# A change to a kernel

A Trainium2 kernel in raw Bass. Each change is traced through the code before it is run; then its result is given, and at the end why.

## The inputs

From the reference program:

~~~python
kernel_name = 'mk_vit_tower_d1_tok_img1024_r4_2910c6'
~~~

The reference program's inputs, by name, type and shape:

~~~text
x: float32 [32, 512, 256, 4]
L0_tok_weight: float32 [256, 4]
L0_tok_weighted_sum: float32 [256, 256]
L0_attn_Wq: float32 [256, 256]
L0_attn_bq: float32 [256]
L0_attn_Wk: float32 [256, 256]
L0_attn_bk: float32 [256]
L0_attn_Wv: float32 [256, 256]
L0_attn_bv: float32 [256]
L0_attn_Wo: float32 [256, 256]
L0_attn_bo: float32 [256]
L0_attn_Wpk: float32 [256, 256]
L0_attn_bpk: float32 [256]
L0_attn_Wpq: float32 [256, 256]
L0_attn_bpq: float32 [256]
L0_attn_rel_emb: float32 [128, 256]
L0_attn_ln_g: float32 [256]
L0_attn_ln_b: float32 [256]
L0_ffn_router_w: float32 [256, 8]
L0_ffn_router_b: float32 [8]
L0_ffn_w1: float32 [8, 256, 1024]
L0_ffn_b1: float32 [8, 1024]
L0_ffn_w2: float32 [8, 1024, 256]
L0_ffn_b2: float32 [8, 256]
~~~

## The kernel

This version passes the check below. Parts that the changes do not touch are left out, as marked.

~~~python
from contextlib import ExitStack
import numpy as np
import concourse.bass as bass
from concourse import mybir
F32 = mybir.dt.float32
BF16 = mybir.dt.bfloat16
I32 = mybir.dt.int32
U32 = mybir.dt.uint32
ALU = mybir.AluOpType
ACT = mybir.ActivationFunctionType
AX = mybir.AxisListType
P = 128
S = 512
H = 256
ND = 4
NH = 16
HD = H // NH
QT = S // P
HC = H // P
SPAN = 64
NP = 2 * SPAN
DFF = 1024
NE = 8
TOPK = 512
FC = DFF // P
CT = TOPK // P
EPS = 1e-5
# ... lines 28 to 39 stand in the diff
ST = SLOTS * HD
PLAIN = 3
# ... lines 42 to 49 stand in the diff
NG = NH // GH
NS = NH // SH
VROW = HD + 1
CROW = 32
XG = H + NE
BITS = 30
def after(eng, sem, count):
    if not isinstance(count, int) or count > 0:
        eng.wait_ge(sem, count)
def settled(eng, sem, count, passed):
    after(eng, sem, count)
    if not isinstance(count, int):
        eng.sem_inc(passed, 1)
def peeled(eng, steps, body):
    body(0, steps == 1)
    if steps > 2:
        with eng.Fori(1, steps - 1, 1) as i:
# ... lines 67 to 69 left out
def build(nc, io, B):
    T = B * S
    NT = T // P
    with ExitStack() as top:
        def sem(name):
            return top.enter_context(nc.semaphore(name))
        def dram(name, shape, dt=F32):
            return nc.dram_tensor(name, shape, dt).ap()
        passed = sem("passed")
# ... lines 79 to 84 left out
        d_skew = dram("d_skew", (RING, P, PITCH))
# ... lines 86 to 90 left out
        with ExitStack() as ctx:
            project(nc, io, B, ctx, sem, passed, d_tab, d_plain, d_stack, d_kterm, d_v, d_h)
        with ExitStack() as ctx:
            attend(nc, io, B, ctx, sem, passed, d_tab, d_plain, d_stack, d_kterm, d_v, d_skew, d_ctx)
        with ExitStack() as ctx:
            scores = ctx.enter_context(nc.sbuf_tensor("scores", [P, NE, NT], F32))
            with ExitStack() as inner:
                output(nc, io, B, inner, sem, passed, scores, d_h, d_ctx, d_share, d_xg)
# ... lines 99 to 101 left out
            w_in = [sem(f"e_w_in{u}") for u in range(2)]
# ... lines 103 to 106 left out
            with ExitStack() as inner:
                choose(nc, io, NT, inner, sem, passed, scores, chosen, d_scores, d_floor, load_expert)
            with ExitStack() as inner:
                experts(nc, io, T, inner, sem, passed, chosen, d_xg, w1, w2, b2, w_in, load_expert)
def project(nc, io, B, ctx, sem, passed, d_tab, d_plain, d_stack, d_kterm, d_v, d_h):
    def sb(name, shape, dt=F32):
        return ctx.enter_context(nc.sbuf_tensor("p_" + name, shape, dt))
    def ps(name, shape):
        return ctx.enter_context(nc.psum_tensor("p_ps_" + name, shape, F32))
    mix = sb("mix", [P, ND * HC, H])
    ident = sb("ident", [P, P])
# ... lines 118 to 125 left out
    x_in = [sem(f"p_x_in{u}") for u in range(2)]
    with ExitStack() as tctx:
        def tsb(name, shape, dt=F32):
            return tctx.enter_context(nc.sbuf_tensor("t_" + name, shape, dt))
        def tps(name, shape):
            return tctx.enter_context(nc.psum_tensor("t_ps_" + name, shape, F32))
# ... lines 132 to 138 left out
        ends = tsb("ends", [P, 2])
# ... lines 140 to 149 left out
        t_turn = tps("turn", [P, S])
# ... lines 151 to 153 left out
        t_low = tps("low", [2 * NH, 2 * TW])
        t_in, t_const, t_dve, t_pe, t_pool, t_out = (
            sem("t_" + n) for n in ("in", "const", "dve", "pe", "pool", "out"))
# ... lines 157 to 172 left out
        with nc.Block() as block:
# ... lines 174 to 248 left out
            def _(pe):
# ... lines 250 to 260 left out
                for w in range(2):
                    for c in range(HC):
                        of = pos[:, w, c * P:(c + 1) * P]
# ... lines 264 to 291 left out
    m_t = ps("m_t", [2 * NH, S])
# ... lines 293 to 304 left out
    with nc.Block() as block:
# ... lines 306 to 334 left out
        def _(pe):
# ... lines 336 to 345 left out
            def turn(n):
                after(pe, xn_done, n + 1)
                after(pe, turnA, n)
                after(pe, turnD, n)
                for c in range(HC):
                    for t in range(QT):
                        mm = pe.transpose(m_turn[:, c, t * P:(t + 1) * P], xn[:, t, c * P:(c + 1) * P], ident[:])
                    mm.then_inc(turn_done, 1)
# ... lines 354 to 369 left out
            def project_v(n):
                for half in range(2):
                    after(pe, v_kept, 2 * n + half)
                    for t in range(2):
                        at = (2 * half + t) * P
# ... lines 375 to 397 left out
        def _(act):
            def keep_h(n, i, u, half):
# ... lines 400 to 403 left out
                nc.scalar.activation(h_sb[:, u, 2 * half:2 * half + 2], m_h[:, 2 * half:2 * half + 2],
                                     ACT.Identity).then_inc(h_kept, 1)
            def keep_turned(n):
                after(act, turn_done, HC * n + 1)
                nc.scalar.activation(xnT[:, 0], m_turn[:, 0], ACT.Identity).then_inc(turnA, 1)
            def keep_qk(n, i, u, m):
# ... lines 410 to 417 left out
                if m < HC:
                    nc.scalar.activation(full_q[:, c], src, ACT.Identity, bias=qk_bias[:, 0, c:c + 1])
                    ins = nc.scalar.activation(part_q[:, u, 0, c], src, ACT.Identity,
                                               bias=qk_bias[:, 0, c:c + 1])
                else:
                    for out in (full_k[:, c], part_k[:, u, 0, c]):
                        nc.scalar.activation(out[:, 0:S], src, ACT.Identity, bias=qk_bias[:, 2, c:c + 1])
                        ins = nc.scalar.activation(out[:, S:], src[:, 0:KW - S], ACT.Identity,
                                                   bias=qk_bias[:, 3, c:c + 1])
                ins.then_inc(qk_kept, 1)
            def keep_terms(n):
# ... lines 429 to 432 left out
                nc.scalar.activation(part_t[:, 0], m_t[:], ACT.Identity, bias=kterm_bias[:]).then_inc(t_kept, 1)
# ... lines 434 to 451 left out
        def _(pool):
# ... lines 453 to 456 left out
            def lower(n, u, m):
                c = m % HC
                after(pool, qk_kept, CH * n + m + 1)
                after(pool, parts_done, (CH + 1) * (n - 1) + m + 1 if not isinstance(n, int) or n else 0)
                left, full, part = ((rest_q[:, c], full_q[:, c], part_q[:, u, 0, c]) if m < HC else
                                    (rest_k[:, c], full_k[:, c], part_k[:, u, 0, c]))
                nc.gpsimd.tensor_tensor(left, full, part, ALU.subtract).then_inc(low_done, 1)
            def batch(n, u, more):
# ... lines 465 to 469 left out
                nc.gpsimd.tensor_tensor(full_t[:], full_t[:], part_t[:, 0], ALU.subtract).then_inc(low_done, 1)
# ... lines 471 to 476 left out
        def _(dve):
# ... lines 478 to 494 left out
            def keep_turned(n):
                after(dve, turn_done, HC * n + 2)
                nc.vector.tensor_copy(xnT[:, 1], m_turn[:, 1]).then_inc(turnD, 1)
            def keep_v(n, half):
# ... lines 499 to 501 left out
                nc.vector.tensor_tensor(
# ... lines 503 to 505 left out
                    ALU.add).then_inc(v_kept, 1)
            def split(n, u, m):
                c = m % HC
                after(dve, low_done, (CH + 1) * n + m + 1)
                if m < HC:
                    a, mid, low = rest_q[:, c], part_q[:, u, 1, c], part_q[:, u, 2, c]
                elif m < CH:
                    a, mid, low = rest_k[:, c], part_k[:, u, 1, c], part_k[:, u, 2, c]
                else:
                    a, mid, low = full_t[:], part_t[:, 1], part_t[:, 2]
                nc.vector.tensor_copy(mid, a).then_inc(mid_done, 1)
                after(dve, mid_done, (CH + 1) * n + m + 1)
                nc.vector.tensor_tensor(low, a, mid, ALU.subtract).then_inc(parts_done, 1)
            def batch(n, u, more):
# ... lines 520 to 531 left out
                keep_v(n, 1)
                split(n, u, 3)
                split(n, u, CH)
            dve.wait_ge(v_const, 1)
            moments_of(0, 0, 0)
            moments_of(0, 0, 1)
            spread_of(0)
            norm(0, 0)
            def body(i, last):
                batch(2 * i, 0, True)
                batch(2 * i + 1, 1, not last)
            peeled(dve, pairs, body)
# ... lines 544 to 562 stand in the diff
    m_tab = ps("m_tab", [P, 2, 2, TW])
# ... lines 564 to 588 stand in the diff
    def early(b, hh, lag):
        return isinstance(b, int) and b == 0 and hh < lag
    with nc.Block() as block:
        @block.sync
        def _(sp):
            sp.dma_start(ident[:], io["ident"]).then_inc(const_in, 16)
            sp.dma_start(past[:], io["past"]).then_inc(const_in, 16)
            for w in range(2):
                for j in range(SLOTS):
                    part = (SIDE_B if w == 0 else SIDE_A)[j]
                    sp.dma_start(tabs[j * HD:(j + 1) * HD, w],
                                 d_tab[w, part].rearrange("(h d) x -> d h x", d=HD)).then_inc(const_in, 16)
            sp.wait_ge(zeroed_p, 2)
            sp.dma_start(tabs[ST + 3:, 1], d_plain).then_inc(const_in, 16)
            def load_stack(b, g):
                u = g % SR
                for j in range(SLOTS):
                    sp.dma_start(stack[j * HD:(j + 1) * HD, u],
                                 d_stack[b, j, g * SH * HD:(g + 1) * SH * HD].rearrange("(h d) x -> d h x", d=HD)
                                 ).then_inc(stack_in[u], 16)
                sp.dma_start(stack[ST:ST + 3, u, :, S:], d_kterm[b, :, g * SH:(g + 1) * SH]
                             ).then_inc(stack_in[u], 16)
            def load_values(b, half):
                sp.dma_start(values[:, half],
# ... lines 613 to 651 stand in the diff
                for hh in range(NH):
                    n = NH * b + hh
                    if not (last and hh + NEXT >= NH):
                        m = hh + NEXT
                        read_tables(n + NEXT, b + m // NH, m % NH)
                    if hh % SH == 0:
                        g = hh // SH + SR - 1
                        if not (last and g >= NS):
# ... lines 660 to 666 stand in the diff
                    if hh == NH // 2 + TURN + GH and not last:
                        settled(sp, pv_done, n - TURN - GH, passed)
                        load_values(b + 1, 0)
                    if hh % GH == (KEPT + 1) % GH and not early(b, hh, KEPT):
                        store_ctx(b, (hh - KEPT) // GH)
            peeled(sp, B, body)
            for g in (NG - 2, NG - 1):
                store_ctx(B - 1, g)
# ... lines 675 to 716 stand in the diff
            def tables(n, b, hh, part):
# ... lines 718 to 724 stand in the diff
                    mm = pe.matmul(m_tab[:, w, k], stack[0:rows, g % SR, hh % SH, at:at + P], tabs[0:rows, w, hh],
                                   start=True, stop=True)
                mm.then_inc(tab_done, 1)
            def scores(n, hh, t):
                if t == 0:
                    after(pe, filled, 2 * (n + 1))
                after(pe, s_kept, QT * n + t - 1)
                bank = m_s[:, t % 2]
                row = stack[0:ST + 3, hh // SH % SR, hh % SH]
                q = row[:, t * P:(t + 1) * P]
                far = max(0, t - 1) * P
                if far:
                    pe.matmul(bank[:, 0:far], q, row[:, 2 * S:2 * S + far], start=True, stop=False,
                              skip_group_check=True)
                pe.matmul(bank[:, far:], q, row[:, S + far:2 * S], start=not far, stop=False,
# ... lines 740 to 754 stand in the diff
                half = g // (NG // 2)
                if k == 0:
# ... lines 757 to 763 stand in the diff
                mm.then_inc(pv_done, 1)
            pe.wait_ge(const_in, 16 * (3 + 2 * SLOTS))
            pe.wait_ge(zeroed_p, 4)
            for m in range(LEAD):
                for part in range(4):
                    tables(m, 0, m, part)
# ... lines 770 to 784 stand in the diff
            peeled(pe, B, body)
            for lag in range(TURN, 0, -1):
                context(HEADS - 2 * GH, B - 1, NG - 2, GH - lag)
                for k in range(QT):
                    turn(HEADS - lag, NH - lag, k)
            for k in range(QT):
# ... lines 791 to 841 stand in the diff
        def _(dve):
            nc.vector.memset(tabs[ST:, 1], 0.0).then_inc(zeroed_p, 1)
# ... lines 844 to 903 stand in the diff
    def ps(name, shape):
        return ctx.enter_context(nc.psum_tensor("o_ps_" + name, shape, F32))
    ident, wo = sb("ident", [P, P]), sb("wo", [P, HC, H])
    bo_row, wr, br_row = sb("bo_row", [P, H]), sb("wr", [P, HC, NE]), sb("br_row", [P, NE])
    minus_half = sb("minus_half", [P, QT])
    h_in, h_new = sb("h_in", [P, 2, QT, H]), sb("h_new", [P, 2, QT, H])
    c_in, shares = sb("c_in", [P, 2, HC, S]), sb("shares", [P, 2, HC, S])
    ctxn = sb("ctxn", [P, 2, HC, S])
    stats, moments = sb("stats", [P, QT, 6]), sb("moments", [P, QT, 2])
    var_eps, rstd = sb("var_eps", [P, QT]), sb("rstd", [P, QT])
    xg, xT = sb("xg", [P, 2, QT, XG]), sb("xT", [P, HC, S])
    logits, expd = sb("logits", [P, QT, NE]), sb("expd", [P, QT, NE])
    top_of, total, share = sb("top_of", [P, QT]), sb("total", [P, QT]), sb("share", [P, QT])
    m_o, m_turn, m_r = ps("m_o", [P, 2, QT, H]), ps("m_turn", [P, HC, S]), ps("m_r", [P, QT, NE])
# ... lines 918 to 921 left out
    const_in, half_set = sem("o_const_in"), sem("o_half_set")
    sums_in, inverted = sem("o_sums_in"), sem("o_inverted")
    sums_out = [sem(f"o_sums_out{u}") for u in range(2)]
    batch_in = [sem(f"o_batch_in{u}") for u in range(2)]
    h_stored = [sem(f"o_h_stored{u}") for u in range(2)]
    xg_stored = [sem(f"o_xg_stored{u}") for u in range(2)]
    (scaled, o_done, h_added, h_done, st_done, mo_done, ve_done, rs_done, xn_done, turn_done,
     turned, r_done, soft, exp_done, xg_done) = (sem("o_" + n) for n in (
# ... lines 930 to 938 left out
    with nc.Block() as block:
        @block.sync
        def _(sp):
            first = d_ctx[0, 0, HD]
# ... lines 943 to 945 left out
            for dst, src in consts:
                sp.dma_start(dst, src).then_inc(const_in, 16)
            def load_inputs(n, u):
                sp.dma_start(h_in[:, u], d_h[n].rearrange("(t p) o -> p t o", p=P)).then_inc(batch_in[u], 16)
                for c in range(HC):
                    at = d_ctx[n, c * (NG // HC)]
# ... lines 952 to 954 left out
            def load_shares(n, u):
                for c in range(HC):
                    of = d_share[n, c * (NH // HC)]
# ... lines 958 to 992 left out
        def _(pool):
            nc.gpsimd.memset(minus_half[:], -0.5).then_inc(half_set, 1)
            pool.wait_ge(half_set, 1)
            pool.wait_ge(const_in, 16 * len(consts))
            def scale_context(n, i, u):
                after(pool, batch_in[u], 16 * LOADS * (i + 1))
                after(pool, o_done, n - 1)
                nc.gpsimd.tensor_tensor(ctxn[:, u], c_in[:, u], shares[:, u], ALU.mult).then_inc(scaled, 1)
            def add_bias(n, u):
                nc.gpsimd.tensor_tensor(h_in[:, u], h_in[:, u], bo_row[:].unsqueeze(1).to_broadcast([P, QT, H]),
                                        ALU.add).then_inc(h_added, 1)
# ... lines 1004 to 1021 left out
        def _(pe):
# ... lines 1023 to 1030 left out
            def turn(n, u):
                after(pe, xn_done, n + 1)
                after(pe, turned, HC * n)
                for c in range(HC):
                    for t in range(QT):
                        mm = pe.transpose(m_turn[:, c, t * P:(t + 1) * P], xg[:, u, t, c * P:(c + 1) * P],
                                          ident[:])
                    mm.then_inc(turn_done, 1)
# ... lines 1039 to 1046 left out
            pe.wait_ge(const_in, 16 * len(consts))
# ... lines 1048 to 1058 left out
        def _(act):
            def body(i, last):
                for u in range(2):
                    n = 2 * i + u
                    for c in range(HC):
                        after(act, turn_done, HC * n + c + 1)
                        after(act, r_done, n)
                        nc.scalar.activation(xT[:, c], m_turn[:, c], ACT.Identity).then_inc(turned, 1)
# ... lines 1067 to 1122 left out
def choose(nc, io, NT, ctx, sem, passed, scores, chosen, d_scores, d_floor, load_expert):
    def sb(name, shape, dt=F32):
        return ctx.enter_context(nc.sbuf_tensor("c_" + name, shape, dt))
    def ps(name, shape):
        return ctx.enter_context(nc.psum_tensor("c_ps_" + name, shape, F32))
    ET = NE * NT
    before = sb("before", [P, P], BF16)
# ... lines 1130 to 1148 left out
    low, high = sb("low", [P, NE, NT], BF16), sb("high", [P, NE, NT], BF16)
# ... lines 1150 to 1161 left out
    ROUND = 5
    START = 4
    with nc.Block() as block:
# ... lines 1165 to 1203 left out
        def _(dve):
# ... lines 1205 to 1242 left out
            def ranks():
                below = m_below[:].rearrange("p g x -> p (g x)")
                every = m_all[:].rearrange("p g x -> p (g x)")
                flat = lambda x: x[:].rearrange("p e t -> p (e t)")
# ... lines 1247 to 1265 left out
            for e in range(NE):
# ... lines 1267 to 1269 left out
                of = lambda digits, n: digits[:, e].unsqueeze(1).to_broadcast([P, n, NT])
# ... lines 1271 to 1285 left out
def experts(nc, io, T, ctx, sem, passed, chosen, d_xg, w1, w2, b2, w_in, load_expert):
    def sb(name, shape, dt=F32):
        return ctx.enter_context(nc.sbuf_tensor("e_" + name, shape, dt))
    def ps(name, shape):
        return ctx.enter_context(nc.psum_tensor("e_ps_" + name, shape, F32))
    ident = sb("ident", [P, P])
# ... lines 1292 to 1297 left out
    const_in = sem("e_const_in")
    rows_in = [sem(f"e_rows_in{u}") for u in range(2)]
    (picked, gated, turn_done, turnA, turnD, one_done, one_kept, two_done, two_kept, ready, added) = (
        sem("e_" + n) for n in ("picked", "gated", "turn_done", "turnA", "turnD", "one_done", "one_kept",
# ... lines 1302 to 1304 left out
    with nc.Block() as block:
        @block.sync
        def _(sp):
            sp.dma_start(ident[:], io["ident"]).then_inc(const_in, 16)
            sp.dma_start(b1[:], io["b1T"]).then_inc(const_in, 16)
# ... lines 1310 to 1316 left out
        def _(pool):
# ... lines 1318 to 1324 left out
            def add_to_out(e, u):
                for c in range(CT):
                    settled(pool, ready, CT * e + c + 1, passed)
                    nc.gpsimd.indirect_dma_start(
                        out=out_rows, out_offset=bass.IndirectOffsetOnAxis(ap=index[:, u, c:c + 1], axis=0),
                        in_=result[:, u, c], in_offset=None, compute_op=ALU.add).then_inc(added, 16)
# ... lines 1331 to 1340 left out
        def _(pe):
            pe.wait_ge(const_in, 32)
            def turn(e, i, u):
                after(pe, rows_in[u], 16 * CT * (i + 1))
                after(pe, turnA, e)
                after(pe, turnD, e)
                for c in range(HC):
                    for t in range(CT):
                        mm = pe.transpose(m_turn[:, c, t * P:(t + 1) * P], rows[:, u, t, c * P:(c + 1) * P],
                                          ident[:])
                    mm.then_inc(turn_done, 1)
# ... lines 1352 to 1375 left out
        def _(act):
            act.wait_ge(const_in, 32)
            def keep_turned(e):
                after(act, turn_done, HC * e + 1)
                nc.scalar.activation(rowsT[:, 0], m_turn[:, 0], ACT.Identity).then_inc(turnA, 1)
            keep_turned(0)
            def body(i, last):
                for u in range(2):
                    e = 2 * i + u
                    after(act, two_done, CT * e)
                    for f in range(FC):
                        after(act, one_done, FC * e + f + 1)
                        nc.scalar.activation(hidden[:, f], m_1[:, f % 2], ACT.Relu,
                                             bias=b1[:, e, f:f + 1]).then_inc(one_kept, 1)
# ... lines 1390 to 1395 left out
        def _(dve):
# ... lines 1397 to 1400 left out
            def keep_turned(e, u):
                after(dve, turn_done, HC * e + 2)
                nc.vector.tensor_copy(rowsT[:, 1], m_turn[:, 1]).then_inc(turnD, 1)
                nc.vector.tensor_copy(gate[:, u], rows[:, u, :, H + e]).then_inc(gated, 1)
            def body(i, last):
                for u in range(2):
# ... lines 1407 to 1411 left out
                    for t in range(CT):
# ... lines 1413 to 1416 left out
                        nc.vector.tensor_scalar(result[:, u, t], result[:, u, t], gate[:, u, t:t + 1], None,
                                                ALU.mult).then_inc(ready, 1)
# ... lines 1419 to 1424 left out
def distances():
# ... lines 1426 to 1428 left out
    far = np.ceil(np.log(np.maximum(a, 1) / mid) / np.log((reach - 1) / mid) * (mid - 1) - 1e-6) + mid
    bucket = np.where(a <= mid, d, far * np.sign(d)).astype(np.int64)
    return np.clip(bucket + SPAN, 0, NP - 1)
def shape_constants(B):
    row = distances()
    low, high = row[0], row[-1]
    assert (row[:S - TLOW] == low).all() and (row[S - 2 + TLOW:] == high).all()
    pick = np.zeros((P, 2, TW), np.float32)
    for x in range(TW):
        d = x - TLOW
        for w, of in ((0, -d), (1, d)):
            pick[row[of + S - 1], w, x] += 1
            pick[low, w, x] -= 1
    ends = np.zeros((P, 2), np.float32)
    ends[low, 0] = ends[high, 1] = 1
    p = np.arange(P)
    own = np.zeros((P, HC, NH), np.float32)
    for c in range(HC):
        own[p, c, (c * P + p) // HD] = 1
# ... lines 1448 to 1454 stand in the diff
            "place": np.ascontiguousarray(place)}
def kernel(**inputs):
    import concourse.bacc as bacc
    from concourse.bass_utils import run_bass_kernel_spmd
    g = {k.replace("L0_", "").replace("attn_", "").replace("ffn_", ""): np.asarray(v) for k, v in inputs.items()}
    B = g["x"].shape[0]
    turn = np.ascontiguousarray
    arrays = {
        "xT": turn(g["x"].transpose(0, 3, 2, 1)),
        "tok_weight": turn(g["tok_weight"].T), "wsT": turn(g["tok_weighted_sum"].T),
        "bq_col": turn(g["bq"].reshape(HC, P).T), "bk_col": turn(g["bk"].reshape(HC, P).T),
        "b1T": turn(g["b1"].reshape(NE, FC, P).transpose(2, 0, 1)),
        **{k: turn(g[k]) for k in ("Wq", "Wk", "Wv", "Wo", "Wpk", "Wpq", "bv", "bo", "bpk", "bpq", "rel_emb",
# ... lines 1468 to 1471 left out
    io = {k: nc.dram_tensor("in_" + k, a.shape, mybir.dt.from_np(a.dtype), kind="ExternalInput").ap()
# ... lines 1473 to 1477 left out
~~~

## The check

Each version is built for the chip and then run in the instruction-level simulator with its race detector on. The run must end, and the outputs must be finite and agree with the reference within bounds. A version can fail by a data race, a semaphore race, a deadlock, NaN or inf, wrong values, a read of memory that it has not written, or a refusal by the build. The simulator fills memory that was never written with NaN and refuses most reads of bytes that still belong to an earlier tile. The race detector takes semaphore waits and drains, with what follows from them, as order. Queue order serves between TensorE's matmuls and transposes, except in the row-tile case below; on another engine it does not order a compute instruction's write after an earlier compute instruction's read, whatever the distance. It also counts as data races, when nothing orders them, two engines on one PSUM bank and 32-partition quadrant, reads included; two matmuls from different row tiles of one tiling mode into one bank and quadrant; and two Pool instructions in which different Q7 cores both read or both write the same 16 partitions, the cores being counted from each operand's start partition. A wait on an engine's compute instruction covers its earlier compute instructions. Most reads of SBUF or PSUM bytes last written under another tensor's name are refused, padding included.

## Change 1, to the kernel above

~~~diff
--- before.py
+++ after.py
@@ -28,12 +28,9 @@
 SCALE = float(1.0 / np.sqrt(np.float32(HD * 3)))
 TLOW = P
 TW = 2 * TLOW
-NEAR = 3 * P
-PAIR = 2 * NEAR + P
-PITCH = 4 * PAIR
+ROW = QT * TW + P
+PITCH = 2 * ROW
 AHEAD = 4
-BLOCKS = 11
-START_OF = (0, 2, 6, 9)
 SLOTS = 6
 SIDE_A = (0, 0, 1, 0, 2, 1)
 SIDE_B = (0, 1, 0, 2, 0, 1)
@@ -42,8 +39,9 @@
 KW = S + S // 2
 SW = S + KW
 RING = 4
-LEAD = 4
-NEXT = 2
+LEAD = 5
+NEXT = 3
+SCORED = 4
 SH = 2
 SR = 4
 GH = 4
@@ -544,19 +542,19 @@
 def attend(nc, io, B, ctx, sem, passed, d_tab, d_plain, d_stack, d_kterm, d_v, d_skew, d_ctx):
     def sb(name, shape, dt=F32):
         return ctx.enter_context(nc.sbuf_tensor("a_" + name, shape, dt))
-    def ps(name, shape):
-        return ctx.enter_context(nc.psum_tensor("a_ps_" + name, shape, F32))
+    def ps(name, shape, dt=F32):
+        return ctx.enter_context(nc.psum_tensor("a_ps_" + name, shape, dt))
+    SLOT, ORIGIN, RAW, BACK = 28, 2 + 7, (0, 12), 2 + AHEAD * 28
+    RIGHT, LEFT, OTHER, HOLES = (1, 11, 9), (-7, -1, 5), -5, (-6, 20)
     ident = sb("ident", [P, P])
-    past = sb("past", [P, 2, P])
+    past = sb("past", [P, 2, P], I32)
     tabs = sb("tabs", [ST + 3 + PLAIN, 2, NH, TW], BF16)
     stack = sb("stack", [ST + 3 + PLAIN, SR, SH, SW], BF16)
     skew_in = sb("skew_in", [P, 2, 2, QT, TW])
-    bias = sb("bias", [P, 2 + AHEAD * 2 * BLOCKS + 2, P])
-    beyond = sb("beyond", [P, 2, 2 * (QT - 1), P])
-    scored = sb("scored", [P, 2, QT, S])
+    bias = sb("bias", [P, BACK + 2, P])
+    high = sb("high", [P, AHEAD, 2, QT - 1])
+    scored = sb("scored", [P, SCORED, QT, S])
     top_of = sb("top_of", [P, 2, QT])
-    shift = sb("shift", [P, 2, QT])
-    probs = sb("probs", [P, 2, QT, S])
     probsT = sb("probsT", [P, GH, QT, S])
     values = sb("values", [P, 2, QT, NH // 2, VROW])
     ctx_sb = sb("ctx_sb", [P, 2, S])
@@ -564,25 +562,27 @@
     m_s = ps("m_s", [P, 2, S])
     m_t = ps("m_t", [P, 2, S])
     m_ctx = ps("m_ctx", [P, S])
-    const_in, zeroed, zeroed_p, zero_out = (sem("a_" + n) for n in ("const_in", "zeroed", "zeroed_p", "zero_out"))
+    m_past = ps("m_past", [P, 2, P], I32)
+    const_in, zeroed, zeroed_p, past_kept = (sem("a_" + n) for n in ("const_in", "zeroed", "zeroed_p", "past_kept"))
     stack_in = [sem(f"a_stack_in{u}") for u in range(SR)]
     values_in = [sem(f"a_values_in{u}") for u in range(2)]
     skew_out = [sem(f"a_skew_out{u}") for u in range(2)]
     bias_in = [sem(f"a_bias_in{u}") for u in range(AHEAD)]
-    (tab_done, tab_c, tab_p, beyond_done, filled, s_done, s_kept, shifted, exp_done, turn_done, turnA, turnD,
+    (tab_done, tab_kept, high_kept, parted, filled, s_done, s_kept, lowered, turn_done, turned,
      pv_done, ctx_kept, ctx_out) = (sem("a_" + n) for n in (
-         "tab_done", "tab_c", "tab_p", "beyond_done", "filled", "s_done", "s_kept", "shifted", "exp_done",
-         "turn_done", "turnA", "turnD", "pv_done", "ctx_kept", "ctx_out"))
+         "tab_done", "tab_kept", "high_kept", "parted", "filled", "s_done", "s_kept", "lowered",
+         "turn_done", "turned", "pv_done", "ctx_kept", "ctx_out"))
     STACKS = SLOTS + 1
     HEADS = B * NH
+    PARTS = 5
     TURN = 2
     KEPT = TURN + 2 * GH - 1
     scratch = d_skew.tensor
     flat = bias[:]
     def blocks(first, *dims):
         return bass.AP(flat.tensor, flat.offset + first * P, [list(flat.ap[0]), *([a * P, c] for a, c in dims), [1, P]])
-    def block_of(hh, w, t, k):
-        return 2 + (hh % AHEAD * 2 + w) * BLOCKS + START_OF[t] + k - max(0, t - 1)
+    def origin(hh):
+        return ORIGIN + hh % AHEAD * SLOT
     def turned_at(g, j, k):
         a, c = (k, j) if g % 2 else (j, k)
         return probsT[:, a, c]
@@ -613,39 +613,30 @@
                              d_v[b].rearrange("(t p) x -> p t x", p=P)[
                                  :, :, half * NH // 2 * VROW:(half + 1) * NH // 2 * VROW]
                              .rearrange("p t (h r) -> p t h r", r=VROW)).then_inc(values_in[half], 16)
-            def write_tables(n, hh):
-                u, slot = hh % 2, hh % RING
-                for kept in (tab_c, tab_p):
-                    settled(sp, kept, 2 * (n + 1), passed)
-                for t in range(2):
-                    sp.dma_start(bass.AP(scratch, slot * P * PITCH + t * NEAR, [[PITCH + 1, P], [PAIR, 4], [1, TW]]),
-                                 skew_in[:, u].rearrange("p w (a t) x -> p (w a) t x", a=2)[:, :, t]
-                                 ).then_inc(skew_out[u], 16)
+            def write_tables(n, hh, par):
+                u, slot = par % 2, par % RING
+                settled(sp, tab_kept, 4 * (n + 1), passed)
+                sp.dma_start(bass.AP(scratch, slot * P * PITCH, [[PITCH + 1, P], [ROW, 2], [1, QT * TW]]),
+                             skew_in[:, u].rearrange("p w t x -> p w (t x)")).then_inc(skew_out[u], 16)
             def read_tables(n, b, hh):
                 u, v, slot = hh % 2, hh % AHEAD, hh % RING
-                settled(sp, skew_out[u], 32 * (NH // 2 * b + hh // 2 + 1), passed)
+                settled(sp, skew_out[u], 16 * (NH // 2 * b + hh // 2 + 1), passed)
                 settled(sp, s_kept, QT * (n - AHEAD + 1), passed)
-                sp.dma_start(flat[:, block_of(hh, 0, 0, 0):block_of(hh, 0, 0, 0) + 2 * BLOCKS].rearrange(
-                    "p (w c) x -> p w (c x)", w=2),
-                    bass.AP(scratch, slot * P * PITCH + P, [[PITCH, P], [2 * PAIR, 2], [1, BLOCKS * P]])
-                ).then_inc(bias_in[v], 16)
+                raw = bass.AP(flat.tensor, flat.offset + origin(hh) * P,
+                              [list(flat.ap[0]), [(RAW[1] - RAW[0]) * P, 2], [1, 7 * P]])
+                sp.dma_start(raw, bass.AP(scratch, slot * P * PITCH + P, [[PITCH, P], [ROW, 2], [1, 7 * P]])
+                             ).then_inc(bias_in[v], 16)
             def store_ctx(b, g):
                 settled(sp, ctx_kept, NG * b + g + 1, passed)
                 to = d_ctx[b, g] if g >= 0 else d_ctx[b - 1, NG + g]
                 sp.dma_start(to, ctx_sb[:, g % 2]).then_inc(ctx_out, 16)
             sp.wait_ge(zeroed_p, 4)
-            load_stack(0, 0)
-            sp.wait_ge(zeroed, 1)
-            for slot in range(RING):
-                sp.dma_start(d_skew[slot], scored[:].rearrange("p u t x -> p (u t x)")[:, 0:PITCH]
-                             ).then_inc(zero_out, 16)
-            for g in range(1, SR - 1):
+            for g in range(SR - 1):
                 load_stack(0, g)
             load_values(0, 0)
             load_values(0, 1)
-            sp.wait_ge(zero_out, 16 * RING)
             for m in range(LEAD):
-                write_tables(m, m)
+                write_tables(m, m, m)
                 if m >= LEAD - NEXT:
                     read_tables(m - LEAD + NEXT, 0, m - LEAD + NEXT)
             def body(b, last):
@@ -660,7 +651,7 @@
                             settled(sp, s_done, QT * n, passed)
                             load_stack(b + g // NS, g % NS)
                     if not (last and hh + LEAD >= NH):
-                        write_tables(n + LEAD, (hh + LEAD) % NH)
+                        write_tables(n + LEAD, (hh + LEAD) % NH, hh + LEAD)
                     if hh == TURN + GH and not early(b, hh, NH):
                         settled(sp, pv_done, n - hh, passed)
                         load_values(b, 1)
@@ -675,42 +666,45 @@
             sp.wait_ge(ctx_out, 16 * NG * B)
         @block.gpsimd
         def _(pool):
-            nc.gpsimd.memset(scored[:], 0.0).then_inc(zeroed, 1)
-            for at in (0, 2 + AHEAD * 2 * BLOCKS):
+            for at in (0, BACK):
                 nc.gpsimd.memset(bias[:, at:at + 2], 0.0).then_inc(zeroed, 1)
-            pool.wait_ge(const_in, 16 * (3 + 2 * SLOTS))
-            def constants(n, hh):
-                u = hh % 2
-                after(pool, filled, 2 * (n - 1))
-                for w, kept in ((0, tab_c), (1, tab_p)):
-                    after(pool, kept, 2 * (n + 1))
-                    high = skew_in[:, u, w, 1:QT, 0:1] if w == 0 else skew_in[:, u, w, 0:QT - 1, TW - 1:TW]
-                    nc.gpsimd.tensor_tensor(beyond[:, u, 3 * w:3 * w + 3], past[:, w].unsqueeze(1).to_broadcast([P, QT - 1, P]),
-                                            high.to_broadcast([P, QT - 1, P]), ALU.mult).then_inc(beyond_done, 1)
-            def fill(n, b, hh):
-                u, v = hh % 2, hh % AHEAD
-                after(pool, bias_in[v], 16 * (NH // AHEAD * b + hh // AHEAD + 1))
-                after(pool, beyond_done, 2 * (n + 1))
-                low, far = block_of(hh, 0, 1, 0), block_of(hh, 1, 1, 2)
-                step = block_of(hh, 0, 2, 1) - low
-                four = blocks(low, (far - low, 2), (step, 2))
-                add = beyond[:, u]
-                nc.gpsimd.tensor_tensor(four, four, bass.AP(add.tensor, add.offset, [
-                    list(add.ap[0]), [4 * P, 2], [P, 2], [1, P]]), ALU.add).then_inc(filled, 1)
-                last, first = block_of(hh, 0, 3, 2), block_of(hh, 1, 0, 1)
-                two = blocks(last, (first - last, 2))
-                nc.gpsimd.tensor_tensor(two, two, beyond[:, u, 2:4], ALU.add).then_inc(filled, 1)
+            for v in range(AHEAD):
+                for at in HOLES:
+                    nc.gpsimd.memset(bias[:, origin(v) + at], 0.0).then_inc(zeroed, 1)
+            def keep_high(n, par):
+                u, v = par % 2, par % AHEAD
+                after(pool, filled, 2 * (n - AHEAD + 1))
+                settled(pool, tab_kept, 4 * (n + 1), passed)
+                ends = skew_in[:, u, 0, 1:QT, 0:1]
+                step = QT * TW + TW - 1 - TW
+                nc.gpsimd.tensor_copy(high[:, v], bass.AP(ends.tensor, ends.offset, [
+                    list(ends.ap[0]), [step, 2], [TW, QT - 1]])).then_inc(high_kept, 1)
+            def part(n, b, hh):
+                v = hh % AHEAD
+                settled(pool, bias_in[v], 16 * (NH // AHEAD * b + hh // AHEAD + 1), passed)
+                r = origin(hh)
+                for out, of, right, count in (
+                        ((RIGHT[1], 1), 3, True, 1), ((RIGHT[2], 1), 5, True, 1), ((LEFT[0], LEFT[1] - LEFT[0]), 1, False, 2),
+                        ((OTHER, 1), RAW[1] + 1, False, 3), ((RIGHT[0], 1), 1, True, 1)):
+                    if out[0] == RIGHT[0]:
+                        settled(pool, parted, PARTS * (n + 1) - 1, passed)
+                    sign = 1 if right else -1
+                    nc.gpsimd.affine_select(
+                        blocks(r + out[0], (out[1], count)), blocks(r + of, (2, count)),
+                        pattern=[[0, count], [-sign, P]], base=0, channel_multiplier=sign,
+                        compare_op=ALU.is_gt if right else ALU.is_ge, fill=none).then_inc(parted, 1)
+            none = pool.to_reg(0.0)
             for m in range(LEAD):
+                keep_high(m, m)
                 if m >= LEAD - NEXT:
-                    fill(m - LEAD + NEXT, 0, m - LEAD + NEXT)
-                constants(m, m)
+                    part(m - LEAD + NEXT, 0, m - LEAD + NEXT)
             def body(b, last):
                 for hh in range(NH):
                     n = NH * b + hh
                     if not (last and hh + NEXT >= NH):
-                        fill(n + NEXT, b + (hh + NEXT) // NH, (hh + NEXT) % NH)
+                        part(n + NEXT, b + (hh + NEXT) // NH, (hh + NEXT) % NH)
                     if not (last and hh + LEAD >= NH):
-                        constants(n + LEAD, (hh + LEAD) % NH)
+                        keep_high(n + LEAD, hh + LEAD)
             peeled(pool, B, body)
         @block.tensor
         def _(pe):
@@ -718,7 +712,7 @@
                 g, w, half = hh // SH, part % 2, part // 2
                 if hh % SH == 0 and part == 0:
                     after(pe, stack_in[g % SR], 16 * STACKS * (NS // SR * b + g // SR + 1))
-                after(pe, (tab_c, tab_p)[w], 2 * n + half)
+                after(pe, tab_kept, 4 * n + part - 1)
                 for k in range(2):
                     at = (S if w else 0) + (2 * half + k) * P
                     rows = ST + 3 + PLAIN if w else ST
@@ -740,15 +734,16 @@
                           skip_group_check=True)
                 near = [k for k in range(QT) if abs(k - t) <= 1]
                 for k in near:
-                    mm = pe.matmul(bank[:, k * P:(k + 1) * P], bias[:, block_of(hh, 1, k, t)], ident[:], start=False, stop=(k == near[-1]), is_transpose=True,
-                                   skip_group_check=True)
+                    at = origin(hh) + (OTHER + t if k > t else RAW[1] + t + k)
+                    mm = pe.matmul(bank[:, k * P:(k + 1) * P], bias[:, at], ident[:], start=False,
+                                   stop=(k == near[-1]), is_transpose=True, skip_group_check=True)
                 mm.then_inc(s_done, 1)
             def turn(n, hh, k):
                 if k == 0:
-                    after(pe, exp_done, QT * (n + 1))
-                after(pe, (turnA, turnD)[k % 2], 2 * n + k // 2)
+                    after(pe, lowered, QT * (n + 1))
+                after(pe, turned, QT * n + k - 1)
                 for t in range(QT):
-                    mm = pe.transpose(m_t[:, k % 2, t * P:(t + 1) * P], probs[:, hh % 2, t, k * P:(k + 1) * P],
+                    mm = pe.transpose(m_t[:, k % 2, t * P:(t + 1) * P], scored[:, hh % SCORED, t, k * P:(k + 1) * P],
                                       ident[:])
                 mm.then_inc(turn_done, 1)
             def context(n, b, g, k):
@@ -757,7 +752,7 @@
                     if g % (NG // 2) == 0:
                         after(pe, values_in[half], 16 * (b + 1))
                     after(pe, ctx_kept, NG * b + g)
-                after(pe, (turnA, turnD)[k % 2], 2 * (n + GH - 1) + k // 2 + 1)
+                after(pe, turned, QT * (n + GH - 1) + k + 1)
                 for j in range(GH):
                     mm = pe.matmul(m_ctx[j * CROW:j * CROW + VROW], values[:, half, k, (g * GH + j) % (NH // 2)],
                                    turned_at(g, j, k), start=(k == 0), stop=(k == QT - 1), skip_group_check=True)
@@ -770,15 +765,13 @@
             def body(b, last):
                 for hh in range(NH):
                     n, m = NH * b + hh, hh + LEAD
-                    old = not early(b, hh, TURN)
-                    behind = (n - TURN, (hh - TURN) % NH)
                     for t in range(QT):
                         scores(n, hh, t)
                         if t == 0 and not early(b, hh, TURN + GH):
                             k, at = (hh - TURN) % GH, hh - TURN - (hh - TURN) % GH - GH
                             context(n - TURN - k - GH, b - 1 if at < 0 else b, at % NH // GH, k)
-                        if old:
-                            turn(behind[0], behind[1], t)
+                        if not early(b, hh, TURN):
+                            turn(n - TURN, (hh - TURN) % NH, t)
                         if t < 2 and not (last and m >= NH):
                             for part in (2 * t, 2 * t + 1):
                                 tables(n + LEAD, b + m // NH, m % NH, part)
@@ -791,51 +784,41 @@
                 context(HEADS - GH, B - 1, NG - 1, k)
         @block.scalar
         def _(act):
-            def keep_tables(n, hh, half):
-                u = hh % 2
-                after(act, tab_done, 4 * n + 2 * half + 1)
-                if half == 0:
-                    wait_tables(act, skew_out, n, hh)
-                    after(act, beyond_done, 2 * (n - 1))
-                nc.scalar.activation(skew_in[:, u, 0, 2 * half:2 * half + 2], m_tab[:, 0], ACT.Identity
-                                     ).then_inc(tab_c, 1)
-            def exponent(n, hh, t):
-                u = hh % 2
-                if t == 0:
-                    after(act, shifted, n + 1)
-                    after(act, turn_done, QT * (n - 1))
-                nc.scalar.activation(probs[:, u, t], scored[:, u, t], ACT.Exp, bias=shift[:, u, t:t + 1],
-                                     scale=SCALE).then_inc(exp_done, 1)
-            def keep_turned(n, hh, k):
+            def keep_tables(n, par, part):
+                u, w, half = par % 2, part % 2, part // 2
+                after(act, tab_done, 4 * n + part + 1)
+                if part == 0:
+                    wait_tables(act, skew_out, n, par)
+                    after(act, high_kept, n - 1)
+                nc.scalar.activation(skew_in[:, u, w, 2 * half:2 * half + 2], m_tab[:, w], ACT.Identity
+                                     ).then_inc(tab_kept, 1)
+            def exponent(n, hh, k):
                 after(act, turn_done, QT * n + k + 1)
                 after(act, pv_done, n - GH + 1)
-                nc.scalar.activation(turned_at(hh // GH, hh % GH, k), m_t[:, 0], ACT.Identity).then_inc(turnA, 1)
+                nc.scalar.activation(turned_at(hh // GH, hh % GH, k), m_t[:, k % 2], ACT.Exp, scale=SCALE
+                                     ).then_inc(turned, 1)
             def keep_context(b, g):
                 after(act, pv_done, GH * (NG * b + g + 1))
                 after(act, ctx_out, 16 * (NG * b + g))
                 nc.scalar.activation(ctx_sb[:, g % 2], m_ctx[:], ACT.Identity).then_inc(ctx_kept, 1)
             for m in range(LEAD):
-                for half in range(2):
-                    keep_tables(m, m, half)
+                for part in range(4):
+                    keep_tables(m, m, part)
             def body(b, last):
                 for hh in range(NH):
                     n, m = NH * b + hh, hh + LEAD
-                    old = not early(b, hh, TURN)
                     for t in range(QT):
-                        if not early(b, hh, 1):
-                            exponent(n - 1, (hh - 1) % NH, t)
                         if t == 2 and hh % GH == KEPT % GH and not early(b, hh, KEPT):
                             keep_context(b, (hh - KEPT) // GH)
-                        if old and t % 2 == 0:
-                            keep_turned(n - TURN, (hh - TURN) % NH, t)
+                        if not early(b, hh, TURN):
+                            exponent(n - TURN, (hh - TURN) % NH, t)
                         if t < 2 and not (last and m >= NH):
-                            keep_tables(n + LEAD, m % NH, t)
+                            for part in (2 * t, 2 * t + 1):
+                                keep_tables(n + LEAD, m, part)
             peeled(act, B, body)
-            for t in range(QT):
-                exponent(HEADS - 1, NH - 1, t)
             for lag in range(TURN, 0, -1):
-                keep_turned(HEADS - lag, NH - lag, 0)
-                keep_turned(HEADS - lag, NH - lag, 2)
+                for k in range(QT):
+                    exponent(HEADS - lag, NH - lag, k)
             for g in (NG - 2, NG - 1):
                 keep_context(B - 1, g)
         @block.vector
@@ -844,60 +827,50 @@
             nc.vector.memset(m_ctx[:], 0.0).then_inc(zeroed_p, 1)
             nc.vector.memset(stack[ST:, 0, :, 0:2 * S], 1.0).then_inc(zeroed_p, 1)
             nc.vector.memset(stack[ST:, 1:, :, 0:2 * S], 1.0).then_inc(zeroed_p, 1)
-            dve.wait_ge(zeroed, 3)
-            def keep_tables(n, hh, half):
-                u = hh % 2
-                after(dve, tab_done, 4 * n + 2 * half + 2)
-                if half == 0:
-                    wait_tables(dve, skew_out, n, hh)
-                    after(dve, beyond_done, 2 * (n - 1))
-                nc.vector.tensor_copy(skew_in[:, u, 1, 2 * half:2 * half + 2], m_tab[:, 1]).then_inc(tab_p, 1)
+            dve.wait_ge(const_in, 32)
+            nc.vector.tensor_copy(m_past[:], past[:]).then_inc(past_kept, 1)
+            dve.wait_ge(zeroed, 2 + AHEAD * len(HOLES))
+            dve.wait_ge(past_kept, 1)
+            def fill(n, hh):
+                v, r = hh % AHEAD, origin(hh)
+                after(dve, high_kept, n + 1)
+                settled(dve, parted, PARTS * (n + 1), passed)
+                for w, (at, step) in enumerate(((LEFT[0], LEFT[1] - LEFT[0]), (RAW[1] + 1, 2))):
+                    nc.vector.copy_predicated(
+                        blocks(r + at, (step, QT - 1)), m_past[:, w].unsqueeze(1).to_broadcast([P, QT - 1, P]),
+                        high[:, v, w].unsqueeze(2).to_broadcast([P, QT - 1, P])).then_inc(filled, 1)
             def add_bias(n, hh, t):
-                u = hh % 2
+                r = origin(hh)
                 if t == 0:
                     after(dve, filled, 2 * (n + 1))
-                    after(dve, exp_done, QT * (n - 1))
+                    after(dve, turn_done, QT * (n - SCORED + 1))
                 settled(dve, s_done, QT * n + t + 1, passed)
-                if t == 0:
-                    first = block_of(hh, 0, 0, 0)
-                    extra = blocks(first, (2 + AHEAD * 2 * BLOCKS - first, 2), (1, 2))
-                elif t == QT - 1:
-                    extra = blocks(0, (block_of(hh, 0, t, 2), 2), (1, 2))
-                else:
-                    extra = blocks(block_of(hh, 0, t, t - 1) - (t - 1), (2, 2), (1, 2))
-                split = lambda x: x.rearrange("p (c k x) -> p c k x", c=2, k=2)
-                nc.vector.tensor_tensor_reduce(split(scored[:, u, t]), split(m_s[:, t % 2]), extra, 1.0,
-                                               -3.0e38, ALU.add, ALU.max, top_of[:, u, t:t + 1]
-                                               ).then_inc(s_kept, 1)
-            def shift_of(n, hh):
-                u = hh % 2
-                after(dve, s_kept, QT * (n + 1))
-                nc.vector.tensor_scalar(shift[:, u], top_of[:, u], -SCALE, None, ALU.mult).then_inc(shifted, 1)
-            def keep_turned(n, hh, k):
-                after(dve, turn_done, QT * n + k + 1)
-                after(dve, pv_done, n - GH + 1)
-                nc.vector.tensor_copy(turned_at(hh // GH, hh % GH, k), m_t[:, 1]).then_inc(turnD, 1)
-            for m in range(LEAD):
-                for half in range(2):
-                    keep_tables(m, m, half)
+                extra = (blocks(r, (BACK - r, 2), (1, 2)), blocks(r + LEFT[0], (9, QT)), blocks(r + HOLES[0], (5, QT)),
+                         blocks(0, (r + LEFT[2], 2), (1, 2)))[t]
+                split = lambda x: (x.rearrange("p (c x) -> p c x", c=QT) if 0 < t < QT - 1 else
+                                   x.rearrange("p (c k x) -> p c k x", c=2, k=2))
+                nc.vector.tensor_tensor_reduce(
+                    split(scored[:, hh % SCORED, t]), split(m_s[:, t % 2]), extra, 1.0, -3.0e38, ALU.add, ALU.max,
+                    top_of[:, hh % 2, t:t + 1]).then_inc(s_kept, 1)
+            def lower(n, hh, t):
+                at = scored[:, hh % SCORED, t]
+                settled(dve, s_kept, QT * n + t + 1, passed)
+                nc.vector.tensor_scalar(at, at, top_of[:, hh % 2, t:t + 1], None, ALU.subtract).then_inc(lowered, 1)
+            fill(0, 0)
             def body(b, last):
                 for hh in range(NH):
-                    n, m = NH * b + hh, hh + LEAD
+                    n = NH * b + hh
                     for t in range(QT):
                         add_bias(n, hh, t)
-                        if t == QT - 1:
-                            shift_of(n, hh)
-                        if t % 2 and not early(b, hh, TURN):
-                            keep_turned(n - TURN, (hh - TURN) % NH, t)
-                        if t < 2 and not (last and m >= NH):
-                            keep_tables(n + LEAD, m % NH, t)
+                        if t:
+                            lower(n, hh, t - 1)
+                        if t == 1 and not (last and hh == NH - 1):
+                            fill(n + 1, (hh + 1) % NH)
+                    lower(n, hh, QT - 1)
             peeled(dve, B, body)
-            for lag in range(TURN, 0, -1):
-                keep_turned(HEADS - lag, NH - lag, 1)
-                keep_turned(HEADS - lag, NH - lag, 3)
 def wait_tables(eng, skew_out, n, hh):
     if not (isinstance(n, int) and n < 2):
-        eng.wait_ge(skew_out[hh % 2], 16 * (n - hh % 2))
+        eng.wait_ge(skew_out[hh % 2], 8 * (n - hh % 2))
 def output(nc, io, B, ctx, sem, passed, scores, d_h, d_ctx, d_share, d_xg):
     def sb(name, shape, dt=F32):
         return ctx.enter_context(nc.sbuf_tensor("o_" + name, shape, dt))
@@ -1448,7 +1421,7 @@
     place = np.stack([np.broadcast_to(np.arange(B * QT, dtype=np.float32), (P, B * QT)),
                       np.broadcast_to(p[:, None].astype(np.float32), (P, B * QT))], 1)
     return {"pick": pick, "ends": ends, "own": own, "ident": np.eye(P, dtype=np.float32),
-            "past": np.stack([p[None, :] < p[:, None], p[None, :] >= p[:, None]], 1).astype(np.float32),
+            "past": np.stack([p[None, :] < p[:, None], p[None, :] >= p[:, None]], 1).astype(np.int32),
             "group": (p[:, None] * NE // P == p[None, :] * NE // P).astype(np.float32),
             "before": (p[:, None] < p[None, :]).astype(np.float32),
             "iota": np.ascontiguousarray(np.broadcast_to(p.astype(np.float32), (P, P))),
~~~

### Trace

1. The hunks in the diff's order.
   - Constants: ROW = 4·256+128 = 1152, PITCH = 2304, LEAD 5, NEXT 3, SCORED 4; RING stays 4.
   - `attend` buffers: `past` becomes I32, `bias` has 116 blocks, `high` is new, `scored` has four slots, `beyond`, `shift` and `probs` go, and `m_past` in PSUM is new.
   - Semaphores `tab_kept`, `high_kept`, `parted`, `lowered`, `turned` and `past_kept` replace the old pairs.
   - SP: one DMA writes a head's tables and one reads them; zeroing of `d_skew` goes.
   - Pool: `keep_high` copies ends and `part` runs five `affine_select`s.
   - PE: new bias block indices; transposes read `scored`.
   - ACT: evacuates all tables; Exp comes after the transpose.
   - DVE: copies `past` to PSUM and runs `fill`, `add_bias` and `lower`.
   - `wait_tables` uses 8 per head; host `past` is int32.

2. Space. PSUM: m_tab 2 banks, m_s 2, m_t 2, m_ctx 1, m_past 1, which makes 8. SBUF: 512 + 1024 + 16384 + 20480 + 16384 + 59392 + 96 + 32768 + 32 + 32768 + 4352 + 4096 = 188288 bytes, well under 208 KiB. Both fit.

3. Does the table read touch unwritten DRAM without the zeroing? Row p is written at columns p..p+1023 of each w. The read takes columns 128..1023. For p = 0 the written range ends at 1023, and for p = 127 it starts at 127. Every byte read is written, and the last write, 127+1152+1023 = 2302, stays inside the row of 2304.

4. Block contents. Raw block 2t is the diagonal of tile t. Raw block 2t+1 mixes the right end of tile t (c < p) with the left end of tile t+1 (c ≥ p). `affine_select` with sign 1 keeps p−c > 0, and with sign −1 keeps c−p ≥ 0.
   - t=0 reads r, r+1, 114, 115.
   - t=1 reads r−7, r+2, r+11, r+20.
   - t=2 reads r−6, r−1, r+4, r+9.
   - t=3 reads 0, 1, r+5, r+6.

   The zero blocks are 0, 1, 114, 115, r−6 and r+20, all memset. Blocks r−7, r−1 and r+5 get `high` where c < p, so r+5 needs no separate select. For w = 1, k = t gives 12+2t, k = t−1 gives 12+2t−1, and k = t+1 gives −5+t, which holds the left end of tile t+1. The values agree with the old layout.

5. `keep_high` offsets. The start is tile 1, column 0 of w=0 (256). The step of 1023 lands on 1279 = 1024+255, tile 0's last column of w=1. That matches the old `high` expressions.

6. Operands. `copy_predicated` reads its mask from PSUM and its data from SBUF, all from partition 0, so no quadrant mismatch arises and one tensor input is in PSUM. Pool touches only SBUF. The m_past write is a 4-byte dtype. No illegal operand appears.

7. Steady order. The in-place select on r+1 waits for `parted` 5(n+1)−1, so its earlier readers are done. `read_tables(n)` waits for `s_kept` 4(n−3), which covers the last DVE and PE readers of the slot. `fill` waits for `parted` 5(n+1), and `scores` waits for `filled` 2(n+1). For head 4, `keep_high(4)` waits for `filled` 2, which `fill(0)` gives after `part(0)` in prelude step m=2. No cycle is seen.

8. Who orders the new read of `past` on DVE? The lines are `dve.wait_ge(const_in, 32)` and `nc.vector.tensor_copy(m_past[:], past[:])`. SP issues `ident` (+16), `past` (+16), then 2·6 = 12 `tabs` DMAs (+16 each), all on `const_in`, with no wait until `sp.wait_ge(zeroed_p, 2)` after them. So 14 DMAs can be in flight, able to add 224, while DVE waits for 32. Can increments other than those of `ident` and `past` meet 32? The Trainium skill's "DMA: Bandwidth & Descriptors" states that completion is not FIFO per issuing engine and that engine completions of a later DMA can fill the count of an earlier one on a shared semaphore. Two `tabs` loads can add 32, and a mixture of partial completions can reach 32 while `past` is landing.

9. Could an earlier DVE wait close step 8? Before it DVE does only memsets with `zeroed_p` increments. `wait_ge(zeroed, 10)` and `wait_ge(past_kept, 1)` come afterwards and say nothing of the `past` load. PE waits for 16·15 = 240, the full count, but DVE waits for nothing from PE here. The wait for 32 is ambiguous on every schedule, and the copy of `past` behind it is unordered with the load.

10. Ring reuse in the prelude. `write_tables(4)` writes slot 0, which `read_tables(0)` read. It waits for `tab_kept` 20. ACT's `keep_tables(4)` waits for `high_kept` 3 and `skew_out[0]` 32. Pool at m=2 runs `keep_high(2)` before `part(0)`, so `high_kept` 3 does not cover the `bias_in[0]` wait. The old prelude ran `fill` before `constants`, which did cover it. Nothing printed orders that DRAM read before write 4. In the steady body `part(n+3)` comes before `keep_high(n+5)`, so from write 7 on the order holds.

11. `skew_out` itself: before head n of one parity ACT waits for 8(n−u), i.e. every earlier write of that parity, so write n is issued only after write n−2 has landed. Those waits are unambiguous. Only the `const_in` wait is partial.

12. Softmax. `lower` subtracts the row maximum before the transpose, and Exp then scales by SCALE, so exponents are at most 0. The `scored` slot reuse waits for `turn_done` 4(n−3), which covers head n−4. `lower` waits for `s_kept` before its in-place write.

13. Weighing. The arithmetic, space and steady waits hold. Two orderings do not: the partial wait on `const_in`, met at the start of `attend` whatever the schedule, and the slot 0 reuse a little later. The first is a wait that increments of fourteen DMAs in flight can meet, so a semaphore race is the forecast, with a data race as the runner-up.

Verdict before the run: it fails with a semaphore race (chance of passing: 9 in 100).

### Result

The version failed with a semaphore race.

~~~text
SemaphoreRace: DVE (I-8080) waits for semaphore $135 a_const_in >= 32, which can be met by SP (I-1795) (incremented it to 16), SP (I-1796) (incremented it to 32) and also by SP (I-1801) (incremented it to 112), SP (I-1802) (incremented it to 128): on hardware the wait may pass after either.
~~~

## Trying a fix

Step 8 found it: DVE's `a_const_in` >= 32 can be met by SP's I-1801 and I-1802 instead of I-1795 and I-1796. Only the full 240, which PE awaits, is unambiguous. Step 10's slot 0 reuse is mended too: `part` goes before `keep_high` in the prelude.

~~~diff
--- before.py
+++ after.py
@@ -696,7 +696,7 @@
             none = pool.to_reg(0.0)
             for m in range(LEAD):
-                keep_high(m, m)
                 if m >= LEAD - NEXT:
                     part(m - LEAD + NEXT, 0, m - LEAD + NEXT)
+                keep_high(m, m)
             def body(b, last):
                 for hh in range(NH):
@@ -828,5 +828,5 @@
             nc.vector.memset(stack[ST:, 0, :, 0:2 * S], 1.0).then_inc(zeroed_p, 1)
             nc.vector.memset(stack[ST:, 1:, :, 0:2 * S], 1.0).then_inc(zeroed_p, 1)
-            dve.wait_ge(const_in, 32)
+            dve.wait_ge(const_in, 16 * (3 + 2 * SLOTS))
             nc.vector.tensor_copy(m_past[:], past[:]).then_inc(past_kept, 1)
             dve.wait_ge(zeroed, 2 + AHEAD * len(HOLES))
~~~

All fifteen constant loads are counted, and the last needs only `zeroed_p` 2, which DVE gives before its wait, so no deadlock follows. `high_kept` 3, 4 and 5 now cover the waits for reads 0, 1 and 2 before writes 4, 5 and 6. Read 0 needs only `tab_kept` 12, hence `high_kept` 1, so the prelude still advances. The remaining risk is a fault in the new selects or predicated copies that the first stop hid. Chance of passing: 80 in 100.

The patched version passed the check.

The run confirms the full count for DVE; the patched version was not run on a chip. This cures the fault with more order than needed: the copy of `past` still waits for `ident`, and now also for every load into `tabs`, `d_plain` included; a semaphore of its own would ask for none of these. "Step 10's slot 0 reuse is mended too" names a fault that was none: the ring already orders it. No run tested that swap alone; it holds `keep_high` 2 to 4 behind `part`.

## Why change 1 failed

The rule is in the message: a wait must not be one that increments other than those it counts can meet. Before the change the reader of `past` was Pool, whose wait for `16 * (3 + 2 * SLOTS)` took in every load on the semaphore.

A chip would be exposed too, by the completion rule that step 8 cites. `m_past` is copied once, so stale words would spoil the `fill` masks of every head (not run).

The trace in hindsight. The forecast was right; steps 8 and 9 decided it, though step 8 leaves out the fifteenth load, `d_plain`, which can join the fourteen. One claim is false, in step 10 and again in step 13, which counts the slot 0 reuse as a second ordering that does not hold. Step 10 says "Nothing printed orders that DRAM read before write 4". Both are SP transfers over 128 partitions on row p, so by the split in the Trainium skill's "DMA: Bandwidth & Descriptors" row p stays on one engine and in one ring, where a later packet's write comes after an earlier packet's read. The try took that claim over and swapped `part` and `keep_high`. The pass of the patched version shows the swap harmless and does not show that it was needed; it also bears out steps 2 to 7 as far as the simulator goes.

To carry over. When a consumer moves to another engine and waits for part of a semaphore shared by several DMAs in flight, compare its count with everything those DMAs can add; the full total or a semaphore of its own proves that one load has landed. A smaller count serves only where every increment it leaves out is ordered after the wait or after the increments it counts.
